# A change to a kernel

A Trainium2 kernel in raw Bass. Each change is traced through the code before it is run; then its result is given, and at the end why.

## The inputs

From the reference program:

~~~python
kernel_name = 'mk_gnn_resnorm_d2_gnn_r32_5a5948'
~~~

The reference program's inputs, by name, type and shape:

~~~text
x: float32 [3125, 32]
src: int32 [103125]
dst: int32 [103125]
edge_attr_16: float32 [103125, 16]
L0_gnn_Wf1: float32 [80, 64]
L0_gnn_bf1: float32 [64]
L0_gnn_Wf2: float32 [64, 64]
L0_gnn_bf2: float32 [64]
L0_gnn_Wn1: float32 [64, 64]
L0_gnn_bn1: float32 [64]
L0_gnn_Wn2: float32 [64, 32]
L0_gnn_bn2: float32 [32]
L1_gnn_W: float32 [64, 32]
L1_gnn_b: float32 [32]
~~~

## The kernel

This version passes the check below. Parts that the changes do not touch are left out, as marked.

~~~python
import concourse.bass as bass
from concourse import mybir
from contextlib import ExitStack
P = 128
N, F = 3125, 32
E, FE = 103125, 16
HID = 64
NB = 25
NP = NB * P
NPS = NP + P
# ... lines 11 to 16 stand in the diff
ES = CS * P
NS = -(-E // ES)
NG = NS * GS
EP = NS * ES
HW = HID + 1
SW = F + 1
R = 3
PARTS = 3
XW = PARTS * F
# ... lines 26 to 38 left out
def build(nc, x, src, dst, ea, Wf1, bf1, Wf2, bf2, Wn1, bn1, Wn2, bn2, W, b, out):
# ... lines 40 to 43 left out
    SRC, DST = 0, 1
    ctx = ExitStack()
    with ctx:
        def sb(name, shape, dt=fp32):
            return ctx.enter_context(nc.sbuf_tensor(name, shape, dt))
        def pb(name, shape):
            return ctx.enter_context(nc.psum_tensor(name, shape, fp32))
        def sem(name):
            return ctx.enter_context(nc.semaphore(name))
        ends_list = [nc.dram_tensor(f"ends_list{i}", (EP,), u16).ap() for i in range(2)]
        row_table = [nc.dram_tensor(f"row_table{i}", (NP, 2 * HID), fp32).ap() for i in range(2)]
        x1_table = nc.dram_tensor("x1_table", (NP, F), fp32).ap()
        hid_sum = [nc.dram_tensor(f"hid_sum{i}", (NPS, HW), fp32).ap() for i in range(G)]
        nei_sum = [nc.dram_tensor(f"nei_sum{i}", (NPS, SW), fp32).ap() for i in range(G)]
        xn = sb("xn", [P, NB, F])
# ... lines 59 to 61 left out
        total = sb("total", [P, NB, SW])
        x1 = sb("x1", [P, NB, F])
        y = sb("y", [P, NB, F])
        centred = sb("centred", [P, NB, F])
        stat = sb("stat", [P, 4, NB])
        shared = sb("shared", [P, max(G * NB * HW, NB * 4 * HID)])
        tables = shared[:, 0:NB * 4 * HID].rearrange("p (j f) -> p j f", j=NB)
        parts = shared[:, 0:G * NB * HW].rearrange("p (t j f) -> p t j f", t=G, j=NB)
        hid_win_sum = sb("hid_win_sum", [HW, NP])
        nei_win_sum = shared[0:SW, 0:NP]
        Wends = sb("Wends", [F + 1, 4 * HID])
        Wsrc = sb("Wsrc", [XW, 2 * HID])
        Wsrc_parts = sb("Wsrc_parts", [XW, PARTS, 2 * HID], bf16)
        Cblk = sb("Cblk", [G * FE, G, 2 * HID])
        Wf2b = sb("Wf2b", [HW, HID])
# ... lines 77 to 83 stand in the diff
        row_no = sb("row_no", [P, P])
        col_no = sb("col_no", [P, 1])
        trash = sb("trash", [P, 1])
        below = sb("below", [P, P])
        ident = sb("ident", [P, P])
        ones = sb("ones", [P, 1])
        zrow = sb("zrow", [P, (NB + 1) * HW])
# ... lines 91 to 106 left out
        win_parts = sb("win_parts", [P, 2, PARTS, 2 * HID], bf16)
# ... lines 108 to 112 left out
        def ring(at, depth, width):
            return no_hots[:, at:at + depth * G * width].rearrange("p (r c f) -> p r c f", r=depth, c=G)
        got = [sb("got_src", [P, R, G, 2 * HID])[:, :, :, :], ring(0, R, 2 * HID)]
        got1 = sb("nei_rows", [P, R, G, SW])
# ... lines 117 to 127 left out
        win_copy = sb("win_copy", [P, SW])
        eaT = sb("eaT", [G * FE, R, P])
        pre_sum = sb("pre_sum", [P, 2, G * 2 * HID])
        hid = sb("hid", [P, 2, G, 2 * HW])
        sums = [sb("sums_src", [P, 2, G, HW])[:, :, :, :], ring(R * G * (2 * HID + P), 2, HW)]
# ... lines 133 to 141 stand in the diff
        ps_win = pb("ps_win", [P, 512])
# ... lines 143 to 148 stand in the diff
        s_ends = sem("ends_in")
        s_iota = sem("iotas_made")
# ... lines 151 to 196 left out
        s_B = sem("hid_used")
        s_sums = sem("sums_ready")
# ... lines 199 to 210 stand in the diff
        s_got1 = [[sem(f"l1_got_{r}_{c}") for c in range(G)] for r in range(R)]
        s_link1 = sem("l1_prep_chain")
# ... lines 213 to 216 left out
        s_put1 = [sem(f"l1_scattered{c}") for c in range(G)]
        s_win1c = sem("l1_window_copied")
# ... lines 219 to 227 stand in the diff
            mine = [g for g in range(GS) if not (windows and g in BY_PE)]
            return mine, R
        def bc_rows(side, s):
            return ends_list[side][ds(s * ES, ES)].rearrange("(a n) -> a n", a=1).to_broadcast([P, ES])
        block = ctx.enter_context(nc.Block())
        @block.sync
        def _(sp):
            sp.wait_ge(s_zero, 1)
            sp.dma_start(xn[0:FULLX, :, :], x.rearrange("(p j) f -> p j f", j=NB)).then_inc(s_x, 16)
            cut0 = (NS - 1) * ES
            cut1 = cut0 + FULLE * CS
            for side, e in ((DST, dst), (SRC, src)):
# ... lines 240 to 242 left out
            with nc.allow_non_contiguous_dma(reason="one base per supertile"):
                sp.dma_start(base_in[:, 0:NS - 1], dst[0:cut0].rearrange("(s e) -> e s", e=ES)[0:1, :]
                             .to_broadcast([P, NS - 1])).then_inc(s_ends, 16)
                sp.dma_start(base_in[:, NS - 1:NS], dst[cut0:cut0 + 1].rearrange("(a n) -> a n", a=1)
                             .to_broadcast([P, 1])).then_inc(s_ends, 16)
            def write_rows(side, j0, j1):
                lo = 2 * HID * (1 - side)
                sp.dma_start(row_table[side].rearrange("(p j) f -> p j f", j=NB)[:, j0:j1, :],
                             tables[:, j0:j1, lo:lo + 2 * HID]).then_inc(s_tab[side], 16)
# ... lines 252 to 254 left out
            half = CHUNKS[NC // 2][0]
            sp.wait_ge(s_rowsd, NC // 2)
            sp.wait_ge(s_rowsa, NC // 2)
            for side in (DST, SRC):
                write_rows(side, 0, half)
            write_list(SRC)
            write_list(DST)
            sp.wait_ge(s_rowsd, NC)
            sp.wait_ge(s_rowsa, NC - 1)
            for side in (DST, SRC):
# ... lines 265 to 268 left out
            def program(windows):
                if windows:
                    sp.wait_ge(s_base, 1)
                def load_ea(n, s, g):
                    sp.wait_ge(s_T, n + 1)
                    cols = slice(g * G, (g + 1) * G)
# ... lines 275 to 284 left out
                def load_window(s):
                    if windows:
                        first = sp.value_load(base_i[0:1, ds(s, 1)], min_val=0, max_val=NP - P)
# ... lines 288 to 305 left out
                with sp.Fori(0, NS - 1) as s:
# ... lines 307 to 315 stand in the diff
                sp.wait_ge(s_n[7], NC)
# ... lines 317 to 325 left out
                if not windows:
                    for t in range(G):
# ... lines 328 to 334 stand in the diff
                program(True)
# ... lines 336 to 338 left out
        def _(pool):
# ... lines 340 to 343 left out
            for t in range(G):
                pool.dma_start(hid_sum[t].rearrange("(p j) f -> p (j f)", p=P), zrow[:, 0:NPS // P * HW]).then_inc(s_put[t], 16)
            pool.wait_ge(s_tab[SRC], 32)
            for t in range(G):
                pool.wait_ge(s_put[t], 16)
            pool.wait_ge(s_flag, 1)
            fast = pool.value_load(flag[0:1, 0:1], min_val=0, max_val=1)
            def program(windows):
                sides = (SRC,) if windows else (SRC, DST)
                if not windows:
                    pool.wait_ge(s_tab[DST], 32)
                    for t in range(G):
                        pool.dma_start(nei_sum[t].rearrange("(p j) f -> p (j f)", p=P), zrow[:, 0:NPS // P * SW]).then_inc(s_put1[t], 16)
# ... lines 357 to 360 left out
                def gather(m, o, columns=range(G)):
                    pool.wait_ge(s_idx, m + 1)
                    pool.nop(nofuse=True)
                    for side in sides:
                        for c in columns:
# ... lines 366 to 369 left out
                def scatter(n, g):
                    pool.wait_ge(s_sums, n + 1)
                    pool.wait_ge(s_prep, n + 1)
                    for c in range(G):
                        pool.wait_ge(s_put[c], 16 * (len(sides) * n + 1))
                    pool.nop(nofuse=True).then_inc(s_sums_free, 1)
                    for j, side in enumerate(sides):
                        for c in range(G):
                            if j:
                                pool.wait_ge(s_put[c], 16 * (len(sides) * n + 2))
                                pool.nop(nofuse=True)
                            pool.indirect_dma_start(
                                out=hid_sum[c], in_=sums[side][:, g % 2, c, :], in_offset=None,
                                out_offset=bass.IndirectOffsetOnAxis(ap=put_idx[side][g][:, c:c + 1], axis=0),
                                compute_op=ALU.add).then_inc(s_put[c], 16)
# ... lines 385 to 416 left out
                def gather1(m, o, columns=range(G)):
                    pool.wait_ge(s_idx1, m + 1)
                    pool.nop(nofuse=True)
                    for c in columns:
                        pool.indirect_dma_start(
                            out=got1[:, o % depth, c, 0:F], out_offset=None, in_=x1_table,
                            in_offset=bass.IndirectOffsetOnAxis(ap=get_idx[SRC][o % depth][:, c:c + 1], axis=0))\
                            .then_inc(s_got1[o % depth][c], 16)
                def scatter1(n, g):
# ... lines 426 to 430 left out
                    for c in range(G):
                        pool.indirect_dma_start(
                            out=nei_sum[c], in_=sums[DST][:, g % 2, c, 0:SW], in_offset=None,
                            out_offset=bass.IndirectOffsetOnAxis(ap=put_idx[DST][g][:, c:c + 1], axis=0),
                            compute_op=ALU.add).then_inc(s_put1[c], 16)
# ... lines 436 to 446 left out
        def _(act):
            def copy_xT(q):
                act.wait_ge(s_xT, q + 1)
                w = CHUNKS[q][1] * P
                nc.scalar.activation(xT[0:F, q % 2, 0:w], (ps_more, ps_win)[q % 2][0:F, 0:w], ACT.Copy).then_inc(s_xTc, 1)
# ... lines 452 to 458 left out
            def row(vector):
                return vector.rearrange("(a n) -> a n", a=1)
# ... lines 461 to 467 stand in the diff
                            for t in range(PARTS)]
            assert len(weights) == W_DMAS
            copy_xT(0)
            for q, (j0, nj) in enumerate(CHUNKS):
                if q + 1 < NC:
# ... lines 473 to 475 left out
                if nj > 2:
                    act.wait_ge(s_rows, q + 1)
                    nc.scalar.activation(tables[:, j0 + 2:j0 + nj, :],
                                         (ps_pre[1], ps_dd[SRC][1])[q % 2][:, 0:(nj - 2) * 4 * HID]
                                         .rearrange("p (j f) -> p j f", f=4 * HID), ACT.Copy).then_inc(s_rowsa, 1)
                if q - ENDS_AT in (SRC, DST):
                    side = q - ENDS_AT
                    for h in range(2):
                        act.wait_ge(s_endsT, 2 * side + h + 1)
                        nc.scalar.activation(ends_T[side][:, 4 * h:4 * h + 4, :],
                                             ps_dd[DST][h][0:TC, :].rearrange("r (t p) -> r t p", t=4), ACT.Copy).then_inc(s_endsTc, 1)
            act.wait_ge(s_flag, 1)
            fast = act.value_load(flag[0:1, 0:1], min_val=0, max_val=1)
            def program(windows):
                sides = (SRC,) if windows else (SRC, DST)
                def copy_eaT(n, g):
                    act.wait_ge(s_T, R + n + 1)
                    nc.scalar.activation(eaT[:, g % R, :], ps_dd[SRC][(g + 1) % 2][0:G * FE, EA_T:512], ACT.Copy).then_inc(s_Tc, 1)
                mine, depth = plan(windows)
                k_mine = len(mine)
                def relu(n, s, g):
# ... lines 497 to 499 left out
                    else:
                        act.wait_ge(s_pre, n + 1)
                        before = ps_pre[g % 2][:, :]
# ... lines 503 to 505 left out
                def copy_xs(s):
                    act.wait_ge(s_xg, HOT + (s + 1) * NB)
                    for k in range(len(BY_PE)):
                        nc.scalar.activation(xs[:, k * G * P:(k + 1) * G * P], ps_src[k][0:XW, :], ACT.Copy).then_inc(s_xgc, 1)
                def col(side, s, g, c):
                    return ends_f[side][:, :].rearrange("p (s c) -> p s c", s=NS)[:, ds(s, 1), g * G + c:g * G + c + 1].rearrange("p a c -> p (a c)")
                def equal(jobs, n, distance, made, room=0):
                    for k, (to, scalars, others) in enumerate(jobs):
# ... lines 514 to 516 left out
                    for k, (to, scalars, others) in enumerate(jobs):
                        act.wait_ge(distance, n * len(jobs) + k + 1)
                        last = nc.scalar.activation(to, apart[room + k][:, :, :], ACT.Relu, bias=ones[:, 0:1], scale=-1.0)
                    last.then_inc(made, 1)
# ... lines 521 to 534 left out
                def copy_sums(n, g):
                    act.wait_ge(s_B, R + n + 1)
                    act.wait_ge(s_sums_free, n + 1)
                    for side in sides:
                        last = nc.scalar.activation(
                            sums[side][:, g % 2, :, :],
                            ps_dd[side][g % 2][:, 0:G * HW].rearrange("p (c f) -> p c f", c=G), ACT.Copy)
# ... lines 542 to 563 left out
                for t in range(NC + 2):
                    if 1 <= t <= NC:
                        q = t - 1
                        w = CHUNKS[q][1] * P
                        act.wait_ge(s_n[2], q + 1)
                        nc.scalar.activation(fT[:, q % 2, 0:w], ps_dd[0][q % 2][0:HID, 0:w], ACT.Copy).then_inc(s_n[3], 1)
                    if 2 <= t:
                        q = t - 2
                        w = CHUNKS[q][1] * P
                        act.wait_ge(s_n[4], q + 1)
# ... lines 574 to 579 stand in the diff
                        to = in_win[:, g % R, :, :] if g in mine else in_win_b[:, BY_PE.index(g), :, :]
                        equal([job_window(to, s, g)], n, s_apart1, s_mask1, g % R)
# ... lines 582 to 584 left out
                def copy_sums1(n, g):
                    act.wait_ge(s_B1, R + n + 1)
                    act.wait_ge(s_sums1_free, n + 1)
                    nc.scalar.activation(
                        sums[DST][:, g % 2, :, 0:SW],
                        ps_dd[DST][g % 2][:, 0:G * SW].rearrange("p (c f) -> p c f", c=G), ACT.Copy).then_inc(s_sums1, 1)
                def copy_xg(s, parity):
                    act.wait_ge(s_xg1, HOT + (s + 1) * NB)
                    act.wait_ge(s_B1, R + s * GS + 1)
                    for k in range(len(BY_PE)):
                        nc.scalar.activation(xg[:, k * G:(k + 1) * G, 0:XW],
                                             ps_src1[parity][k][:, 0:G * XW].rearrange("p (c f) -> p c f", c=G), ACT.Copy).then_inc(s_xg1c, 1)
# ... lines 597 to 600 left out
                def step1(s, parity, g):
# ... lines 602 to 608 left out
                    if windows and g == GS - 1:
                        act.wait_ge(s_B1, R + n + 1)
                        nc.scalar.activation(win_copy[:, :], ps_win[:, 0:SW], ACT.Copy).then_inc(s_win1c, 1)
                with act.Fori(0, NS // 2 - 1) as pair:
                    for parity in range(2):
                        for g in range(GS):
                            step1(pair * 2 + parity, parity, g)
# ... lines 616 to 624 stand in the diff
                program(True)
            with act.Else():
                program(False)
        @block.vector
        def _(dve):
            chain = [0]
            def link(ins):
                chain[0] += 1
                ins.then_inc(s_chain, 1)
                dve.wait_ge(s_chain, chain[0])
            v = nc.vector
            v.memset(ends[DST][:, NS - 1, :], PAD_NODE)
            v.memset(ends[SRC][:, NS - 1, :], PAD_NODE)
# ... lines 638 to 644 stand in the diff
            v.memset(xg[:, :, XW:XW + 1], 1.0)
            v.memset(got1[:, :, :, F:SW], 1.0)
# ... lines 647 to 651 left out
            link(v.tensor_copy(col_no[:, :], col_i[:, :]))
            v.tensor_scalar(trash[:, :], col_no[:, :], float(TRASH), None, ALU.add)
            v.tensor_scalar(below[:, :], row_no[:, :], col_no[:, 0:1], None, ALU.is_lt)
            v.tensor_scalar(ident[:, :], row_no[:, :], col_no[:, 0:1], None, ALU.is_equal).then_inc(s_const, 1)
            def bases():
                link(v.tensor_scalar(base[:, :], base_in[:, :], float(NP - P), None, ALU.min))
            def distances():
                link(v.tensor_tensor(local[:, :, :], ends[DST][:, :, :],
                                     base[:, :].rearrange("p (s a) -> p s a", a=1).to_broadcast([P, NS, CS]), ALU.subtract))
            def farthest():
                flat = local[:, :, :].rearrange("p s c -> p (s c)")
                v.tensor_reduce(out=reach[:, 0:1], in_=flat, axis=AX, op=ALU.max)
                link(v.tensor_reduce(out=reach[:, 1:2], in_=flat, axis=AX, op=ALU.min))
                v.tensor_scalar(reach[:, 2:3], reach[:, 0:1], P - 0.5, None, ALU.is_gt)
                link(v.tensor_scalar(reach[:, 1:2], reach[:, 1:2], -0.5, None, ALU.is_lt))
                v.tensor_tensor(reach[:, 3:4], reach[:, 1:2], reach[:, 2:3], ALU.add).then_inc(s_reach, 1)
# ... lines 668 to 672 left out
            for q, (j0, nj) in enumerate(CHUNKS):
                dve.wait_ge(s_rows, q + 1)
                w = min(nj, 2)
                v.tensor_copy(tables[:, j0:j0 + w, :], (ps_pre[0], ps_dd[SRC][0])[q % 2][:, 0:w * 4 * HID]
# ... lines 677 to 684 left out
            v.tensor_scalar(base_p[:, :], base[:, :], col_no[:, 0:1], None, ALU.add)
            v.memset(hid_win_sum[:, :], 0.0)
            for side in range(2):
                v.tensor_scalar(trash_shift[side][:, :, :], ends[side][:, :, :], -1.0, trash[:, 0:1], ALU.mult, ALU.add)
# ... lines 689 to 693 left out
            def split_x(whole):
                return split(whole[:, :, :], [xparts[:, :, t * F:(t + 1) * F] for t in range(PARTS)], centred[:, :, :], link)
            split_x(xn).then_inc(s_xp, 1)
# ... lines 697 to 699 left out
            def program(windows):
# ... lines 701 to 722 left out
                def prep(n, s, g):
                    count = [0]
                    def after(ins):
                        count[0] += 1
                        ins.then_inc(s_link, 1)
# ... lines 728 to 738 left out
                def add(n, s, g):
# ... lines 740 to 745 left out
                    ins = v.tensor_tensor(acc, ps_pre[g % 2][:, :],
                                          got[SRC][:, o % depth, :, :].rearrange("p c f -> p (c f)"), ALU.add)
                    if not windows:
                        ins.then_inc(s_a, 1)
                        dve.wait_ge(s_a, n + 1)
                        ins = v.tensor_tensor(acc, acc, got[DST][:, o % depth, :, :].rearrange("p c f -> p (c f)"), ALU.add)
                    ins.then_inc(s_add, 1)
                def flush(s, whole, width, at, ready, need, signal):
                    first = dve.value_load(base_before[0:1, ds(s, 1)], min_val=0, max_val=NP - P)
                    dve.wait_ge(ready, need)
                    v.tensor_tensor(whole[0:width, ds(first, P)], whole[0:width, ds(first, P)],
                                    ps_win[0:width, at:at + P], ALU.add).then_inc(signal, 1)
                def one_hots(s, piece, again, used, made):
                    if piece[0] == 0:
                        dve.wait_ge(s_bc[SRC], 16 * (s + 1 + again))
                    for j in piece:
                        dve.wait_ge(used, s * NB + (HOT if j == 0 else j + 1))
                        v.tensor_scalar(one_of[:, j % HOT, :],
                                        ends_bc[SRC][:, ds(s % 2, 1), BY_PE[0] * G * P:BY_PE[0] * G * P + WIDE].rearrange("p a e -> p (a e)"),
                                        node_no[:, j:j + 1], None, ALU.is_equal).then_inc(made, 1)
                def ahead(s, g, again, used, made):
                    if windows and g in PIECES and not (isinstance(s, int) and g in EARLY):
                        one_hots(s + 1 if g in EARLY else s, PIECES[g], again, used, made)
# ... lines 769 to 774 left out
                def split_window(s):
                    count = [0]
                    def after(ins):
                        count[0] += 1
                        ins.then_inc(s_split, 1)
                        dve.wait_ge(s_split, s * 3 + count[0])
                    dve.wait_ge(s_win_in, 16 * (s + 1))
                    at = ds(s % 2, 1)
                    split(win_rows[:, at, :].rearrange("p a f -> p (a f)"),
                          [win_parts[:, at, t, :].rearrange("p a f -> p (a f)") for t in range(PARTS)],
# ... lines 785 to 789 left out
                if windows:
# ... lines 791 to 794 left out
                    dve.wait_ge(s_w, 16 * W_DMAS)
                    split(Wsrc[:, :], [Wsrc_parts[:, t, :] for t in range(PARTS)], rest[0:XW, :], link).then_inc(s_Wp, 1)
                def step(s, g):
# ... lines 798 to 801 left out
                    if g in mine:
                        add(n, s, g)
# ... lines 804 to 816 left out
                for g in range(GS):
                    step(NS - 1, g)
# ... lines 819 to 830 stand in the diff
                        v.tensor_tensor(hT[:, t % 2, 0:nj * P].rearrange("f (j p) -> f j p", j=nj),
                                        ps_pre[t % 2][0:HW, 0:nj * P].rearrange("f (j p) -> f j p", j=nj),
                                        hid_cols[:, j0:j0 + nj, :], ALU.add).then_inc(s_n[1], 1)
                    if t >= 3:
                        j0, nj = CHUNKS[t - 3]
                        dve.wait_ge(s_n[6], t - 2)
                        v.tensor_tensor(y[:, j0:j0 + nj, :], xn[:, j0:j0 + nj, :],
# ... lines 838 to 843 stand in the diff
                    link(v.tensor_scalar(stat[:, 0, :], stat[:, 0, :], 1.0 / F, None, ALU.mult))
                    link(v.tensor_tensor(centred[:, :, :], source[:, :, :], across(stat[:, 0, :]), ALU.subtract))
                    link(v.tensor_tensor(y2[:, :, :], centred[:, :, :], centred[:, :, :], ALU.mult))
                    v.tensor_reduce(out=stat[:, 1, :], in_=y2[:, :, :], axis=AX, op=ALU.add).then_inc(s_sq, 1)
# ... lines 848 to 855 stand in the diff
                    split_x(x1).then_inc(s_xp, 1)
                    v.memset(nei_win_sum, 0.0)
                def prep1(n, s, g):
                    count = [0]
                    def after(ins):
                        count[0] += 1
                        ins.then_inc(s_link1, 1)
# ... lines 863 to 866 left out
                for o in range(depth):
                    copy_idx(0, o, (SRC,), s_idx1)
# ... lines 869 to 873 left out
                def step1(s, g):
# ... lines 875 to 879 left out
                    if windows and g - 1 in mine:
                        for c in range(G):
                            dve.wait_ge(s_got1[g - 1][c], 16 * (s + 1))
                        next_idx(s, g - 1, (SRC,), s_idx1)
                    ahead(s, g, NS, s_xg1, s_one1)
                    if windows and g == 0:
                        flush(s, nei_win_sum, SW, P, s_win1n, s + 1, s_win1_free)
                    if not windows:
                        dve.wait_ge(s_B1, R + n + 1)
                        next_idx(s, g, (SRC,), s_idx1)
# ... lines 890 to 892 left out
                for g in range(GS):
# ... lines 894 to 921 stand in the diff
                program(False)
        @block.tensor
        def _(pe):
            pe.wait_ge(s_const, 1)
            pe.wait_ge(s_x, 16)
            def x_T(q):
                j0, nj = CHUNKS[q]
                for j in range(nj):
                    last = nc.tensor.transpose((ps_more, ps_win)[q % 2][0:F, j * P:(j + 1) * P], xn[:, j0 + j, :], ident[:, :])
                last.then_inc(s_xT, 1)
            def turn_ends(side):
                pe.wait_ge(s_endsf, side + 1)
                for h in range(2):
                    if side:
                        pe.wait_ge(s_endsTc, h + 1)
                    for t in range(4):
                        first = (4 * h + t) * TC
                        last = nc.tensor.transpose(ps_dd[DST][h][0:TC, t * P:(t + 1) * P], ends_f[side][:, first:first + TC], ident[:, :])
# ... lines 940 to 942 left out
            for q, (j0, nj) in enumerate(CHUNKS):
                if q + 1 < NC:
# ... lines 945 to 949 left out
                for j in range(nj):
                    bank = ((ps_pre, ps_dd[SRC])[q % 2])[j // 2]
                    last = nc.tensor.matmul(bank[:, j % 2 * 4 * HID:(j % 2 + 1) * 4 * HID],
                                            xT[:, q % 2, j * P:(j + 1) * P], Wends[:, :], start=True, stop=True)
                last.then_inc(s_rows, 1)
                if q - ENDS_AT in (SRC, DST):
# ... lines 956 to 958 left out
            pe.wait_ge(s_rowsd, NC)
            pe.wait_ge(s_rowsa, NC - 1)
            pe.wait_ge(s_flag, 1)
            fast = pe.value_load(flag[0:1, 0:1], min_val=0, max_val=1)
            def program(windows):
                sides = (SRC,) if windows else (SRC, DST)
# ... lines 965 to 967 left out
                def ea_T(n, s, g):
# ... lines 969 to 973 left out
                    nc.tensor.transpose(
                        ps_dd[SRC][(g + 1) % 2][0:G * FE, EA_T:512],
                        ea_in[g % R][:, :, :].rearrange("p c f -> p (c f)"), ident[:, :]).then_inc(s_T, 1)
# ... lines 977 to 1000 left out
                def ahead(s, g, made, used, product):
                    if windows and g in PIECES and not (isinstance(s, int) and s == NS - 1 and g in EARLY):
                        for j in PIECES[g]:
                            pe.wait_ge(made, (s + 1 if g in EARLY else s) * NB + j + 1)
                            product(j).then_inc(used, 1)
                def columns(j):
                    for k in range(len(BY_PE)):
                        last = nc.tensor.matmul(ps_src[k][0:XW, :], xparts[:, j, :], one_of[:, j % HOT, k * G * P:(k + 1) * G * P],
                                                start=j == 0, stop=j == NB - 1)
                    return last
# ... lines 1011 to 1017 left out
                def use(n, s, g):
# ... lines 1019 to 1030 left out
                    for side in sides:
                        for c in range(G):
                            h0 = HW * (1 - side)
                            last = nc.tensor.matmul(ps_dd[side][g % 2][:, c * HW:(c + 1) * HW], same[side][:, g % R, c, :],
                                                    hid[:, g % 2, c, h0:h0 + HW], start=True, stop=True)
                    last.then_inc(s_B, 1)
                def turn(s):
                    pe.wait_ge(s_win1c, s + 1)
                    pe.nop(nofuse=True)
                    nc.tensor.transpose(ps_win[0:SW, P:2 * P], win_copy[:, :], ident[:, :]).then_inc(s_win1n, 1)
                pe.wait_ge(s_w, 16 * W_DMAS)
# ... lines 1042 to 1050 left out
                for g in EARLY:
                    ahead(-1, g, s_one, s_xg, columns)
                if windows:
                    pe.wait_ge(s_Wp, 1)
                def step(s, g):
# ... lines 1056 to 1064 left out
                    ahead(s, g, s_one, s_xg, columns)
                with pe.Fori(0, NS - 2) as s:
                    for g in range(GS):
                        step(s, g)
# ... lines 1069 to 1077 stand in the diff
                        last.then_inc(s_n[0], 1)
                    if 1 <= t <= NC:
                        q = t - 1
                        w = CHUNKS[q][1] * P
                        pe.wait_ge(s_n[1], q + 1)
                        nc.tensor.matmul(ps_dd[0][q % 2][0:HID, 0:w], Wf2b[:, :], hT[:, q % 2, 0:w], start=True, stop=True).then_inc(s_n[2], 1)
                    if 2 <= t <= NC + 1:
                        q = t - 2
                        w = CHUNKS[q][1] * P
                        pe.wait_ge(s_n[3], q + 1)
                        nc.tensor.matmul(ps_dd[1][q % 2][0:HID, 0:w], Wn1s[:, :], fT[:, q % 2, 0:w], start=True, stop=True).then_inc(s_n[4], 1)
                    if t >= 3:
# ... lines 1090 to 1092 left out
                            pe.wait_ge(s_n[7], q - 1)
                        for j in range(CHUNKS[q][1]):
# ... lines 1095 to 1100 stand in the diff
                        pe.wait_ge(s_win1_free, s + 1)
                    if g not in mine:
                        k = BY_PE.index(g)
                        pe.wait_ge(s_xg1c, s * len(BY_PE) + k + 1)
                        for c in range(G):
                            for t in range(PARTS):
                                width = SW if t == PARTS - 1 else F
                                last = nc.tensor.matmul(ps_win[:, 0:width], in_win_b[:, k, c, :], xg[:, k * G + c, t * F:t * F + width],
                                                        start=False, stop=g == GS - 1 and c == G - 1 and t == PARTS - 1)
# ... lines 1110 to 1114 left out
                    for c in range(G):
                        if windows:
                            last = nc.tensor.matmul(ps_win[:, 0:SW], in_win[:, g % R, c, :], got1[:, o % depth, c, :],
                                                    start=o == 0 and c == 0, stop=False)
                        else:
                            last = nc.tensor.matmul(ps_dd[DST][g % 2][:, c * SW:(c + 1) * SW], same[DST][:, g % R, c, :],
                                                    got1[:, o % depth, c, :], start=True, stop=True)
                    last.then_inc(s_B1, 1)
# ... lines 1123 to 1128 stand in the diff
                def step1(s, parity, g):
                    if not windows:
# ... lines 1131 to 1138 left out
                        for g in range(GS):
                            step1(pair * 2 + parity, parity, g)
# ... lines 1141 to 1171 stand in the diff
                program(False)
_INS = ['x', 'src', 'dst', 'edge_attr_16', 'L0_gnn_Wf1', 'L0_gnn_bf1', 'L0_gnn_Wf2', 'L0_gnn_bf2', 'L0_gnn_Wn1',
        'L0_gnn_bn1', 'L0_gnn_Wn2', 'L0_gnn_bn2', 'L1_gnn_W', 'L1_gnn_b']
_OUTS = [((N, F), 'float32')]
def kernel(**inputs):
# ... lines 1177 to 1186 left out
    for i, (shape, dtype) in enumerate(_OUTS):
# ... lines 1188 to 1193 left out
~~~

## The check

Each version is built for the chip and then run in the instruction-level simulator with its race detector on. The run must end, and the outputs must be finite and agree with the reference within bounds. A version can fail by a data race, a semaphore race, a deadlock, NaN or inf, wrong values, a read of memory that it has not written, or a refusal by the build. The simulator fills memory that was never written with NaN and refuses most reads of bytes that still belong to an earlier tile.

## Change 1, to the kernel above

~~~diff
--- before.py
+++ after.py
@@ -11,6 +11,7 @@
 PAD_NODE = N
 TRASH = N + 1
 CHUNKS = [(j, min(4, NB - j)) for j in range(0, NB, 4)]
+HALVES = [(0, 12), (12, 13)]
 G = 4
 GS = 6
 CS = G * GS
@@ -77,7 +78,8 @@
         Wn1s = sb("Wn1s", [HID, HID])
         bn1s = sb("bn1s", [HID, 1])
         Wn2b = sb("Wn2b", [HID + 1, F])
-        Wb = sb("Wb", [2 * F + 1, F])
+        Wself = sb("Wself", [F + 1, F])
+        Wnei = sb("Wnei", [SW, SW])
         eps = sb("eps", [P, 1])
         row_i = sb("row_i", [P, P], i32)
         col_i = sb("col_i", [P, 1], i32)
@@ -133,9 +135,10 @@
         spare = [ends_bc[i][:, :, :].rearrange("p a e -> p (a e)").bitcast(fp32) for i in range(2)]
         def two(room, rows, at):
             return room[0:rows, at:at + 8 * P].rearrange("k (a n) -> k a n", a=2)
-        nT, uT, fT = two(spare[0], 2 * F + 1, 0), two(spare[0], HID + 1, 8 * P), two(spare[0], HID, 16 * P)
+        nT, uT, fT = two(spare[0], SW, 0), two(spare[0], HID + 1, 8 * P), two(spare[0], HID, 16 * P)
         xT, hT = two(spare[1], F + 1, 0), two(spare[1], HW, 8 * P)
-        cat = zrow[:, 0:NB * 2 * F].rearrange("p (j f) -> p j f", j=NB)
+        squares = zrow[:, 0:NB * F].rearrange("p (j f) -> p j f", j=NB)
+        x1W = xn
         ps_pre = [pb(f"ps_pre{i}", [P, 512]) for i in range(2)]
         ps_dd = [[pb(f"ps_dd{i}_{j}", [P, 512]) for j in range(2)] for i in range(2)]
         ps_more = pb("ps_more", [P, 512])
@@ -143,6 +146,8 @@
         ps_src = ps_dd[DST] + [ps_more]
         ps_src1 = (ps_src, ps_pre + ps_dd[SRC][0:1])
         EA_T = 512 - P
+        def x1T(windows):
+            return xT if windows else nT
         s_w = sem("weights_in")
         s_we = sem("first_weights_in")
         s_x = sem("x_in")
@@ -199,12 +204,16 @@
         s_sums_free = sem("sums_free")
         s_put = [sem(f"hid_scattered{c}") for c in range(G)]
         s_win_free = sem("ps_win_free")
-        s_parts = sem("hid_sums_in")
+        s_parts = [sem(f"hid_sums_in{h}") for h in range(2)]
         s_psum = sem("hid_summed")
         s_n = [sem(f"node_step{i}") for i in range(10)]
         s_ln = sem("layer_norm_chain")
         s_sq = sem("sqrt_asked")
         s_sqd = sem("sqrt_done")
+        s_x1T = sem("x1_transposed")
+        s_x1Tc = sem("x1_T_copied")
+        s_x1W = sem("x1_products_made")
+        s_x1Wc = sem("x1_products_copied")
         s_x1 = sem("x1_ready")
         s_x1t = sem("x1_table_written")
         s_idx1 = sem("l1_get_idx_ready")
@@ -219,9 +228,13 @@
         s_win1n = sem("l1_window_turned")
         s_win1_free = sem("l1_ps_win_free")
         s_parts1 = sem("l1_sums_in")
-        s_m = [sem(f"l1_node_step{i}") for i in range(10)]
+        s_total = sem("neighbour_sums_ready")
+        s_totalT = sem("neighbour_sums_transposed")
+        s_totalTc = sem("neighbour_sums_T_copied")
+        s_nei = sem("neighbour_products_made")
+        s_y = sem("result_ready")
         s_out = sem("out_written")
-        W_DMAS = 2 * G + 2 + 1 + 1 + 2 + 2 + 2 * PARTS
+        W_DMAS = 2 * G + 2 + 1 + 1 + 2 + 3 + 2 * PARTS
         NC = len(CHUNKS)
         ENDS_AT = 3
         def plan(windows):
@@ -307,9 +320,11 @@
                     supertile(s)
                 supertile(NS - 1)
                 puts = NG if windows else 2 * NG
-                for t in range(G):
-                    sp.wait_ge(s_put[t], 16 * (1 + puts))
-                    sp.dma_start(parts[:, t, :, :], hid_sum[t][0:NP, :].rearrange("(p j) f -> p j f", j=NB)).then_inc(s_parts, 16)
+                for h, (j0, nj) in enumerate(HALVES):
+                    for t in range(G):
+                        sp.wait_ge(s_put[t], 16 * (1 + puts))
+                        sp.dma_start(parts[:, t, j0:j0 + nj, :],
+                                     hid_sum[t][0:NP, :].rearrange("(p j) f -> p j f", j=NB)[:, j0:j0 + nj, :]).then_inc(s_parts[h], 16)
                 sp.wait_ge(s_x1, 1)
                 sp.dma_start(x1_table.rearrange("(p j) f -> p j f", j=NB), x1[:, :, :]).then_inc(s_x1t, 16)
                 again = SRC if windows else DST
@@ -328,7 +343,7 @@
                         sp.wait_ge(s_put1[t], 16 * (1 + NG))
                         sp.dma_start(parts[:, t, :, 0:SW], nei_sum[t][0:NP, :].rearrange("(p j) f -> p j f", j=NB)).then_inc(s_parts1, 16)
                 sp.wait_ge(s_x1t, 16)
-                sp.wait_ge(s_m[9], 1)
+                sp.wait_ge(s_y, 1)
                 sp.dma_start(out.rearrange("(p j) f -> p j f", j=NB), y[0:FULLX, :, :]).then_inc(s_out, 16)
                 sp.wait_ge(s_out, 16)
             with sp.If(fast == 1):
@@ -461,7 +476,7 @@
             C = Wf1[2 * F:2 * F + FE, :]
             weights = [(Wn1s[:, :], Wn1), (bn1s[:, :], bn1.rearrange("(n a) -> n a", a=1)),
                        (Wf2b[0:HID, :], Wf2), (Wf2b[HID:HW, :], row(bf2)), (Wn2b[0:HID, :], Wn2), (Wn2b[HID:HID + 1, :], row(bn2)),
-                       (Wb[0:2 * F, :], W), (Wb[2 * F:2 * F + 1, :], row(b))]
+                       (Wself[0:F, :], W[0:F, :]), (Wself[F:F + 1, :], row(b)), (Wnei[0:F, 0:F], W[F:2 * F, :])]
             for k in range(2):
                 weights += [(Cblk[c * FE:(c + 1) * FE, c, k * HID:(k + 1) * HID], C) for c in range(G)]
                 weights += [(Wsrc[t * F:(t + 1) * F, k * HID:(k + 1) * HID], Wf1[F * (1 - k):F * (2 - k), :])
@@ -574,6 +589,13 @@
                         nc.scalar.activation(uT[0:HID, q % 2, 0:w], ps_dd[1][q % 2][0:HID, 0:w], ACT.Relu, bias=bn1s[:, 0:1]).then_inc(s_n[5], 1)
                 act.wait_ge(s_sq, 1)
                 nc.scalar.activation(stat[:, 2, :], stat[:, 1, :], ACT.Sqrt, bias=eps[:, 0:1], scale=1.0 / F).then_inc(s_sqd, 1)
+                for q, (j0, nj) in enumerate(CHUNKS):
+                    act.wait_ge(s_x1T, q + 1)
+                    nc.scalar.activation(x1T(windows)[0:F, q % 2, 0:nj * P], ps_pre[q % 2][0:F, 0:nj * P], ACT.Copy).then_inc(s_x1Tc, 1)
+                for h, (j0, nj) in enumerate(HALVES):
+                    act.wait_ge(s_x1W, h + 1)
+                    nc.scalar.activation(x1W[:, j0:j0 + nj, :], ps_dd[SRC][h][:, 0:nj * F].rearrange("p (j f) -> p j f", j=nj),
+                                         ACT.Copy).then_inc(s_x1Wc, 1)
                 def masks1(n, s, g):
                     act.wait_ge(s_B1, n + 1)
                     if windows:
@@ -616,9 +638,10 @@
                 for s in (NS - 2, NS - 1):
                     for g in range(GS):
                         step1(s, s % 2, g)
-                for q, (j0, nj) in enumerate(CHUNKS):
-                    act.wait_ge(s_m[3], q + 1)
-                    nc.scalar.activation(nT[0:2 * F, q % 2, 0:nj * P], ps_pre[q % 2][0:2 * F, 0:nj * P], ACT.Copy).then_inc(s_m[4], 1)
+                if not windows:
+                    for q, (j0, nj) in enumerate(CHUNKS):
+                        act.wait_ge(s_totalT, q + 1)
+                        nc.scalar.activation(nT[:, q % 2, 0:nj * P], ps_dd[SRC][q % 2][0:SW, 0:nj * P], ACT.Copy).then_inc(s_totalTc, 1)
                 act.wait_ge(s_sq, 2)
                 nc.scalar.activation(stat[:, 2, :], stat[:, 1, :], ACT.Sqrt, bias=eps[:, 0:1], scale=1.0 / F).then_inc(s_sqd, 1)
             with act.If(fast == 1):
@@ -638,7 +661,9 @@
             v.memset(xn[96:P, :, :], 0.0)
             v.memset(Cblk[:, :, :], 0.0)
             v.memset(Wends[F:F + 1, :], 0.0)
+            v.memset(Wnei[:, :], 0.0)
             v.memset(zrow[:, :], 0.0).then_inc(s_zero, 1)
+            v.memset(Wnei[F:SW, F:SW], 1.0)
             v.memset(xT[F:F + 1, :, :], 1.0)
             v.memset(ones[:, :], 1.0)
             v.memset(eps[:, :], EPS)
@@ -819,12 +844,18 @@
                 if windows:
                     flush(NS, hid_win_sum, HW, 0, s_B, R + NG, s_win_free)
                 v.memset(uT[HID:HID + 1, :, :], 1.0)
-                dve.wait_ge(s_parts, 16 * G)
-                link(v.tensor_tensor(parts[:, 0, :, :], parts[:, 0, :, :], parts[:, 1, :, :], ALU.add))
-                link(v.tensor_tensor(parts[:, 2, :, :], parts[:, 2, :, :], parts[:, 3, :, :], ALU.add))
-                v.tensor_tensor(parts[:, 0, :, :], parts[:, 0, :, :], parts[:, 2, :, :], ALU.add).then_inc(s_psum, 1)
+                def add_tables(q):
+                    j0, nj = CHUNKS[q]
+                    table = [parts[:, t, j0:j0 + nj, :] for t in range(G)]
+                    dve.wait_ge(s_parts[j0 >= HALVES[1][0]], 16 * G)
+                    v.tensor_tensor(table[0], table[0], table[1], ALU.add)
+                    link(v.tensor_tensor(table[2], table[2], table[3], ALU.add))
+                    v.tensor_tensor(table[0], table[0], table[2], ALU.add).then_inc(s_psum, 1)
+                add_tables(0)
                 hid_cols = hid_win_sum[:, :].rearrange("f (p j) -> f j p", j=NB)
                 for t in range(NC + 3):
+                    if t + 1 < NC:
+                        add_tables(t + 1)
                     if t < NC:
                         j0, nj = CHUNKS[t]
                         dve.wait_ge(s_n[0], t + 1)
@@ -838,6 +869,7 @@
                                         (ps_more, ps_win)[(t - 3) % 2][:, 0:nj * F].rearrange("p (j f) -> p j f", j=nj),
                                         ALU.add).then_inc(s_n[7], 1)
                 def layer_norm(dest, source, turn):
+                    y2 = squares
                     def across(small):
                         return small.rearrange("p (j a) -> p j a", a=1).to_broadcast([P, NB, F])
                     link(v.tensor_reduce(out=stat[:, 0, :], in_=source[:, :, :], axis=AX, op=ALU.add))
@@ -848,8 +880,8 @@
                     dve.wait_ge(s_sqd, turn)
                     link(v.reciprocal(stat[:, 3, :], stat[:, 2, :]))
                     return v.tensor_tensor(dest[:, :, :], centred[:, :, :], across(stat[:, 3, :]), ALU.mult)
-                y2 = cat[:, :, 0:F]
                 dve.wait_ge(s_n[7], NC)
+                v.memset(x1T(windows)[F:F + 1, :, :], 1.0)
                 layer_norm(x1, y, 1).then_inc(s_x1, 1)
                 if windows:
                     dve.wait_ge(s_x1, 1)
@@ -894,28 +926,24 @@
                     step1(NS - 1, g)
                 if windows:
                     flush(NS, nei_win_sum, SW, P, s_win1n, NS + 1, s_win1_free)
-                    for h, (j0, nj) in enumerate(((0, 15), (15, 10))):
-                        dve.wait_ge(s_m[0], h + 1)
-                        v.tensor_copy(total[:, j0:j0 + nj, :],
-                                      ps_pre[h][:, 0:nj * SW].rearrange("p (j f) -> p j f", j=nj)).then_inc(s_m[1], 1)
                 else:
                     dve.wait_ge(s_parts1, 16 * G)
                     link(v.tensor_tensor(parts[:, 0, :, 0:SW], parts[:, 0, :, 0:SW], parts[:, 1, :, 0:SW], ALU.add))
                     link(v.tensor_tensor(parts[:, 2, :, 0:SW], parts[:, 2, :, 0:SW], parts[:, 3, :, 0:SW], ALU.add))
-                    v.tensor_tensor(total[:, :, :], parts[:, 0, :, 0:SW], parts[:, 2, :, 0:SW], ALU.add).then_inc(s_m[1], 2)
-                v.memset(nT[2 * F:2 * F + 1, :, :], 1.0)
-                dve.wait_ge(s_m[1], 2)
-                v.tensor_copy(cat[:, :, 0:F], x1[:, :, :])
-                link(v.tensor_scalar(stat[:, 0:1, :].rearrange("p a j -> p j a"), total[:, :, F:SW], 1.0, None, ALU.max))
-                link(v.reciprocal(stat[:, 1, :], stat[:, 0, :]))
-                v.tensor_tensor(cat[:, :, F:2 * F], total[:, :, 0:F],
-                                stat[:, 1, :].rearrange("p (j a) -> p j a", a=1).to_broadcast([P, NB, F]), ALU.mult).then_inc(s_m[2], 1)
-                for h, (j0, nj) in enumerate(((0, 16), (16, 9))):
-                    dve.wait_ge(s_m[5], h + 1)
-                    ins = v.scalar_tensor_tensor(y[:, j0:j0 + nj, :], ps_dd[1][h][:, 0:nj * F].rearrange("p (j f) -> p j f", j=nj),
-                                                 0.0, x1[:, j0:j0 + nj, :], ALU.max, ALU.add)
+                    v.tensor_tensor(total[:, :, :], parts[:, 0, :, 0:SW], parts[:, 2, :, 0:SW], ALU.add).then_inc(s_total, 1)
+                dve.wait_ge(s_x1Wc, 2)
+                for h, (j0, nj) in enumerate(HALVES):
+                    dve.wait_ge(s_nei, h + 1)
+                    at = slice(j0, j0 + nj)
+                    made = ps_pre[h][:, 0:nj * SW].rearrange("p (j f) -> p j f", j=nj)
+                    link(v.tensor_scalar(stat[:, 0:1, at].rearrange("p a j -> p j a"), made[:, :, F:SW], 1.0, None, ALU.max))
+                    link(v.reciprocal(stat[:, 1, at], stat[:, 0, at]))
+                    link(v.tensor_tensor(y[:, at, :], made[:, :, 0:F],
+                                         stat[:, 1, at].rearrange("p (j a) -> p j a", a=1).to_broadcast([P, nj, F]), ALU.mult))
+                    link(v.tensor_tensor(y[:, at, :], y[:, at, :], x1W[:, at, :], ALU.add))
+                    ins = v.scalar_tensor_tensor(y[:, at, :], y[:, at, :], 0.0, x1[:, at, :], ALU.max, ALU.add)
                 link(ins)
-                layer_norm(y, y, 2).then_inc(s_m[9], 1)
+                layer_norm(y, y, 2).then_inc(s_y, 1)
             with dve.If(fast == 1):
                 program(True)
             with dve.Else():
@@ -1069,9 +1097,9 @@
                 for s in (NS - 2, NS - 1):
                     for g in range(GS):
                         step(s, g)
-                pe.wait_ge(s_psum, 1)
                 for t in range(NC + 3):
                     if t < NC:
+                        pe.wait_ge(s_psum, t + 1)
                         j0, nj = CHUNKS[t]
                         for j in range(nj):
                             last = nc.tensor.transpose(ps_pre[t % 2][0:HW, j * P:(j + 1) * P], parts[:, 0, j0 + j, :], ident[:, :])
@@ -1095,6 +1123,24 @@
                             last = nc.tensor.matmul((ps_more, ps_win)[q % 2][:, j * F:(j + 1) * F], uT[:, q % 2, j * P:(j + 1) * P],
                                                     Wn2b[:, :], start=True, stop=True)
                         last.then_inc(s_n[6], 1)
+                pe.wait_ge(s_x1, 1)
+                def x1_T(q):
+                    j0, nj = CHUNKS[q]
+                    for j in range(nj):
+                        last = nc.tensor.transpose(ps_pre[q % 2][0:F, j * P:(j + 1) * P], x1[:, j0 + j, :], ident[:, :])
+                    last.then_inc(s_x1T, 1)
+                x1_T(0)
+                for q, (j0, nj) in enumerate(CHUNKS):
+                    if q + 1 < NC:
+                        x1_T(q + 1)
+                    pe.wait_ge(s_x1Tc, q + 1)
+                    for j in range(j0, j0 + nj):
+                        h = int(j >= HALVES[1][0])
+                        at = (j - HALVES[h][0]) * F
+                        last = nc.tensor.matmul(ps_dd[SRC][h][:, at:at + F], x1T(windows)[:, q % 2, (j - j0) * P:(j - j0 + 1) * P],
+                                                Wself[:, :], start=True, stop=True)
+                    if j0 + nj in (HALVES[1][0], NB):
+                        last.then_inc(s_x1W, 1)
                 def use1(n, s, g):
                     pe.wait_ge(s_mask1, n + 1)
                     if windows and g == 0:
@@ -1123,6 +1169,7 @@
                 if windows:
                     pe.wait_ge(s_xp, 2)
                 pe.wait_ge(s_n[7], NC)
+                pe.wait_ge(s_x1Wc, 2)
                 if windows:
                     for g in EARLY:
                         ahead(-1, g, s_one1, s_xg1, lambda j: rows(j, ps_src1[0]))
@@ -1141,31 +1188,32 @@
                 for s in (NS - 2, NS - 1):
                     for g in range(GS):
                         step1(s, s % 2, g)
+                def products(j0, nj, columns):
+                    for j in range(j0, j0 + nj):
+                        h = int(j >= HALVES[1][0])
+                        at = (j - HALVES[h][0]) * SW
+                        last = nc.tensor.matmul(ps_pre[h][:, at:at + SW], columns(j), Wnei[:, :], start=True, stop=True)
+                    if j0 + nj in (HALVES[1][0], NB):
+                        last.then_inc(s_nei, 1)
                 if windows:
                     turn(NS)
                     pe.wait_ge(s_win1_free, NS + 1)
                     win_cols = nei_win_sum.rearrange("f (p j) -> f j p", j=NB)
-                    for h, (j0, nj) in enumerate(((0, 15), (15, 10))):
+                    for j0, nj in HALVES:
+                        products(j0, nj, lambda j: win_cols[:, j, :])
+                else:
+                    pe.wait_ge(s_total, 1)
+                    def total_T(q):
+                        j0, nj = CHUNKS[q]
                         for j in range(nj):
-                            last = nc.tensor.matmul(ps_pre[h][:, j * SW:(j + 1) * SW], win_cols[:, j0 + j, :], ident[0:SW, 0:SW],
-                                                    start=True, stop=True)
-                        last.then_inc(s_m[0], 1)
-                pe.wait_ge(s_m[2], 1)
-                def cat_T(q):
-                    j0, nj = CHUNKS[q]
-                    for j in range(nj):
-                        last = nc.tensor.transpose(ps_pre[q % 2][0:2 * F, j * P:(j + 1) * P], cat[:, j0 + j, :], ident[:, :])
-                    last.then_inc(s_m[3], 1)
-                cat_T(0)
-                for q, (j0, nj) in enumerate(CHUNKS):
-                    if q + 1 < NC:
-                        cat_T(q + 1)
-                    pe.wait_ge(s_m[4], q + 1)
-                    for j in range(j0, j0 + nj):
-                        last = nc.tensor.matmul(ps_dd[1][j // 16][:, j % 16 * F:(j % 16 + 1) * F],
-                                                nT[:, q % 2, (j - j0) * P:(j - j0 + 1) * P], Wb[:, :], start=True, stop=True)
-                    if j0 + nj in (16, NB):
-                        last.then_inc(s_m[5], 1)
+                            last = nc.tensor.transpose(ps_dd[SRC][q % 2][0:SW, j * P:(j + 1) * P], total[:, j0 + j, :], ident[:, :])
+                        last.then_inc(s_totalT, 1)
+                    total_T(0)
+                    for q, (j0, nj) in enumerate(CHUNKS):
+                        if q + 1 < NC:
+                            total_T(q + 1)
+                        pe.wait_ge(s_totalTc, q + 1)
+                        products(j0, nj, lambda j: nT[:, q % 2, (j - j0) * P:(j - j0 + 1) * P])
             with pe.If(fast == 1):
                 program(True)
             with pe.Else():
~~~

### Trace

1. Hunks in order, without judgement.
- `HALVES = [(0, 12), (12, 13)]` is new.
- `Wb` becomes `Wself` [33, 32] and `Wnei` [33, 33].
- `nT` shrinks to 33 rows; `cat` becomes `squares` (still in `zrow`); `x1W = xn`. `x1T(windows)` names `xT` or `nT`.
- Semaphores: `s_parts` is split in two, four x1 semaphores come in, and `s_m` (10) is replaced by five. `W_DMAS` gains 1.
- SP loads `parts` by halves, and its wait before the `out` DMA is now on `s_y`.
- ACT: weight list; x1T copies from `ps_pre`; x1W copies from `ps_dd[SRC]`; the final nT copies run only without windows.
- DVE: memsets of `Wnei`, `add_tables` per chunk, a ones row in x1T, a new tail.
- PE: `s_psum` wait per chunk, x1 transposes and products, a wait on `s_x1Wc`, final `products`.

2. Counts. Semaphores: +1 +4 -10 +5 = 0, so no growth. The named weight DMAs are Wn1, bn1, Wf2, bf2, Wn2, bn2, two for `Wself`, one for `Wnei` = 9. With 8 for Cblk and 6 for Wsrc this is 23, and `W_DMAS` = 8+2+1+1+2+3+6 = 23, which agrees with the assert. SBUF grows by about 132 bytes per partition; the total cannot be formed from the printed lines.

3. `Wnei` contents. `v.memset(Wnei[:, :], 0.0)` precedes the zrow memset carrying `s_zero`. Could the weight DMA land before the zeroing? The lines at the start of ACT's weight issue are left out, but `Cblk` is zeroed in the same place and loaded by the same list. The element [32, 32] is set to 1.0 by a second memset after the zrow memset, starting on partition 32. This is a DVE write after a DVE write with no wait. The Trainium skill calls VectorE strict FIFO and says the next op does not start until the pipe empties; its stale-data warning concerns a read. The DMA covers [0:32, 0:32], which is disjoint from that element. PE's first wait, `s_const`, comes from a later DVE instruction, and `s_w` covers the DMAs. The matrix is therefore W's lower half, with zero border and 1 in the corner.

4. Halved loads and `add_tables`. The chunks start at 0, 4, 8, 12, 16, 20, 24, with the last of size 1. Chunks 0, 4, 8 lie inside columns 0..11 and select `s_parts[0]`; from 12 on, `s_parts[1]`. Each semaphore receives four DMAs, 64 in total, and the wait is 16*G = 64, so no partial total can satisfy it.
In `add_tables`, the first sum into `table[0]` carries no increment; the second is linked; the third reads both. Is the first finished? The linked instruction is later on the same strict FIFO engine, so its completion puts the first behind it. The `reach` lines have the same shape: reach[0:1] is written, reach[1:2] is linked, and then reach[0:1] is read.

5. Layer 0 node pipeline. At t=0 DVE has run add_tables(0) and add_tables(1), then waits `s_n[0]` ≥ 1. PE waits `s_psum` ≥ 1, transposes columns 0..3 and increments. At t=3 PE needs `s_psum` ≥ 4; DVE performs add_tables(3) at t=2, before waiting for anything from t=3. At t=6 it needs 7, made at t=5. There is no cycle. DVE adds on chunk t+1 while PE reads chunk t of `parts[:, 0]`, and those columns are disjoint.
For the bank `ps_pre[t % 2]`, PE at t-1 waited `s_n[1]` ≥ t-1, so the DVE read of chunk t-2 is complete. At t=0, `s_psum` follows all layer 0 adds, and with windows the flush on `s_B`.

6. Where x1T lives. With windows it is `xT` in spare[1], while SP's second pass reloads `again = SRC`, spare[0]. Without windows it is `nT` in spare[0], and the reload is DST, spare[1]. The choice avoids each reload. The old node buffers hT and uT start at 8*P, beyond x1T's 0..8*P. Row F is set to 1.0 after `s_n[7]` reaches NC and before `s_x1`, which PE waits on.

7. x1 pipeline by hand. x1_T(0) writes ps_pre[0], and iteration 0 issues x1_T(1) into ps_pre[1], then waits `s_x1Tc` ≥ 1 and multiplies. Iteration 1 issues x1_T(2) into ps_pre[0], whose copy 0 is done. ACT overwrites x1T slot 0 only after `s_x1T` ≥ 3, and that increment follows the products of chunk 0 in PE program order. Iteration 6 issues no transpose, waits 7, and multiplies one column. All seven copies match seven increments.
Outputs: half 0 takes 12*32 = 384 columns of ps_dd[SRC][0], half 1 takes 13*32 = 416 of ps_dd[SRC][1]. Increments come where j0+nj is 12 and 25, giving 2. ACT copies only after its seven x1T copies, which need neither half, so no deadlock arises.

8. Overwriting `xn`. Its late reader is `v.tensor_tensor(y..., xn...)` in layer 0. ACT's write waits `s_x1W`, after PE's `s_x1`, after DVE's layer norm of all of y. The earlier split and transposes are older still. The layer 1 residual uses `x1`. No printed later line reads the old xn.

9. Bank reuse in layer 1. `ps_src1[1]` is ps_pre plus ps_dd[SRC][0]. Could a window product overwrite x1 products before ACT copies them? PE executes `pe.wait_ge(s_x1Wc, 2)` before any early product. That also means the x1T copies out of ps_pre are complete, because they precede the x1W copies on ACT. DVE waits `s_x1Wc` before reading x1W at the end.

10. Squares and the shared area. `squares` covers zrow 0..799, where `cat[:, :, 0:F]` covered 32 of each 64 columns up to 1600. Could a zero-fill DMA of nei_sum still be reading zrow? It reads columns 0..857, part of which the earlier layout already wrote at the same moment. The pool lines deciding that wait are left out. The hid_sum fills are waited for explicitly. The nei_win_sum memset still follows the layer norm, after PE's reads of `parts`.

11. Tail with windows. PE waits `s_win1_free` ≥ NS+1, then `products` multiplies the 33-row columns by Wnei into ps_pre[h]; half 1 is 13*33 = 429 columns, within one bank. The last copies out of ps_pre for the odd supertile 33 were waited for through `s_xg1c`. DVE reads ps_pre[0] after `s_nei` ≥ 1 while PE writes ps_pre[1], a different bank.

12. Tail without windows. `total` signals `s_total`; transposes alternate ps_dd[SRC][q % 2] with the same one-ahead ordering as step 7. nT is fully rewritten on rows 0..32, so the count reaches row 32. Old x1T readers in nT are earlier PE instructions. `ps_dd[SRC]` was emptied by ACT before `s_x1Wc`.

13. Arithmetic. Column 32 of `made` is the count; max with 1, reciprocal, multiply, add x1@Wself + b, then relu and residual. Dividing after the product equals dividing before it. Each dependent DVE step is linked, including `link(ins)` before the layer norm, and each instruction takes at most one PSUM tensor. The views are [P, nj, 1] on both sides. SP's `s_y` has one increment.

14. Weighing. No fault was found. The riskiest new access is the layer 1 products into ps_pre and ps_dd[SRC][0] over uncopied x1 results, closed by `pe.wait_ge(s_x1Wc, 2)`. What remains uncertain is the unwaited double memset of `Wnei`, the hidden allocations and the hidden pool wait on zrow. The forecast is a pass.

Verdict before the run: it passes the check (chance of passing: 85 in 100).

### Result

The version failed with a data race.

~~~text
RaceCondition: Single-core race (core 0)
WRITE(Wnei) without proper synchronization with prior op WRITE(Wnei) which is DVE instruction #6, but this WRITE is only synchronized with DVE instructions through #0.
Prior Instruction I-5069 : DVE Memset out=[dt.float32@Wnei_set:[[33, 33], [1, 33]]] mode=Const constant=0 
Current Instruction I-5071 : DVE Memset out=[dt.float32@Wnei_set+1088:[[33, 1], [1, 1]]] mode=Const constant=1065353216 
~~~

## Trying a fix

The message names two DVE writes of `Wnei`. The prior one, I-5069 and DVE instruction #6, is `v.memset(Wnei[:, :], 0.0)` over 33 by 33 elements. The current one, I-5071, starts at offset 1088 = 32 * 33 + 32, the corner that `v.memset(Wnei[F:SW, F:SW], 1.0)` sets, and is synchronized only through #0. The change added both lines. The zrow memset between them increments `s_zero`, but DVE waits on nothing, so issue order alone orders the overlapping writes; step 3 wrongly took that as enough. The repair must make DVE wait for the zeroing before the corner write. `link` supplies an increment and a wait, and leaves the zeroing ahead of `s_zero`. In `add_tables`, the linked second add already covers the first, as in the `reach` lines.

~~~diff
--- before.py
+++ after.py
@@ -662,5 +662,5 @@
             v.memset(Cblk[:, :, :], 0.0)
             v.memset(Wends[F:F + 1, :], 0.0)
-            v.memset(Wnei[:, :], 0.0)
+            link(v.memset(Wnei[:, :], 0.0))
             v.memset(zrow[:, :], 0.0).then_inc(s_zero, 1)
             v.memset(Wnei[F:SW, F:SW], 1.0)
~~~

DVE now waits for the zeroing of `Wnei` before it issues the zrow memset and the corner write, so the reported pair is ordered. `link` is defined above and counts its own increments, so later waits on `s_chain` stay consistent and no space is added. The weight DMA likely waits on `s_zero` in a left-out line. The remaining risk is a second fault in the many new bank and buffer reuses that this early stop hid. Chance of passing: 79 in 100.

The patched version passed the check.

The pass confirms that the overlapping `Wnei` writes were the only fault the check found; the patched version was not run on a chip. The wait orders the pair. It also holds the `zrow` memset behind the zeroing, although the two write different buffers. `dve.wait_ge(s_zero, 1)` before the corner write would also order the pair. "The repair must make DVE wait" is too strong: two DVE memsets that share no element need no wait. That the weight DMA waits on `s_zero` stayed a guess at left-out lines.

## Why change 1 failed

The message gives the deciding rule: two overlapping writes on DVE need a synchronised order, queue order notwithstanding. Before the change `Wb` was filled by DMAs alone in the printed lines, so no such pair existed. The Trainium skill's VectorE page models an instruction as held when its output starts in another quadrant than the last SBUF output; the corner starts on partition 32, `zrow` on 0. A held instruction starts only when every earlier Vector instruction has finished, so by that model the chip orders this pair even without the wait. The checker does not count that hold and is stricter here.

The trace in hindsight. Step 3 found the pair, "a DVE write after a DVE write with no wait", and closed it with strict FIFO and the emptying pipe. It left out the page's addition that a next op which is not held starts earlier, so the emptying pipe is no general guarantee. It also took the stale-data warning, which concerns reads, to mean that writes needed no wait. Its "disjoint from that element" compared the corner with the DMA, not with the full zeroing, which contains it.

The printed `link` helper exists to order DVE against itself, and neither memset used it, so the missing wait could be seen before the run. Step 14 named the double memset as uncertain yet still forecast a pass.

Step 10 leaned partly on the earlier layout having written part of the same `zrow` bytes, which proves no order. The patched version keeps that code and passes. Step 4's unlinked first sum also stands: DVE waits on the later linked increment, which covers it. The `s_zero` increment likewise follows the first `Wnei` memset, but DVE did not wait on it before the corner memset.

To carry over. When two DVE instructions write one buffer, as a full memset and a patch of one element do, intersect the two regions. If they overlap, look before the second for an explicit drain or a semaphore wait that covers the first, for example on its own increment, on that of a later DVE compute instruction, or on that of another engine that had waited for it. Judge the checker's demand and the chip's queue behaviour separately.
